# Routed-expert gate/up product rewritten as a three-term float32r split, with the parts made on ScalarE and VectorE

A Trainium2 kernel in raw Bass, reviewed for correctness before it was run.

## The reference

~~~python
import numpy as np
import jax
import jax.numpy as jnp
def _softmax(x, axis=-1):
    return jax.nn.softmax(x, axis=axis)
def _gelu(x):
    return jax.nn.gelu(x, approximate=True)
def _silu(x):
    return jax.nn.silu(x)
def _sigmoid(x):
    return jax.nn.sigmoid(x)
def _layernorm(x, axis=-1, eps=1e-05):
    m = jnp.mean(x, axis=axis, keepdims=True)
    v = jnp.var(x, axis=axis, keepdims=True)
    return (x - m) / jnp.sqrt(v + eps)
def _scatter_add(tgt, idx, src, axis=0):
    return tgt.at[idx].add(src)
def _segment_sum(src, seg, n):
    return jax.ops.segment_sum(src, seg, n)
kernel_name = 'mk_adaln_ffn_d1_seqx_r4_78fc6b'
def setup_inputs(seed: int=0):
    np.random.seed(seed)
    _w = jnp.asarray
    def _rec_inputs():
        import jax
        import jax.numpy as jnp
        _rk = jax.random.key(seed)
        x = 7.22e-05 + 1 * jax.random.normal(jax.random.fold_in(_rk, 1), (32, 256, 256), jnp.float32)
        _lenS = 256 - jax.random.randint(jax.random.fold_in(_rk, 7), (32,), 0, max(1, 256 // 4) + 1, jnp.int32)
        _lenS2 = 256 - jax.random.randint(jax.random.fold_in(_rk, 8), (32,), 0, max(1, 256 // 4) + 1, jnp.int32)
        cond_512 = 0.0061147 + 1.02565 * jax.random.normal(jax.random.fold_in(_rk, 11), (32, 128), jnp.float32)
        return (x, cond_512)
    x, cond_512 = _rec_inputs()
    def _L0_cond_setup():
        import jax, jax.numpy as jnp
        import numpy as np
        import math
        HEAD_NUM = 16
        EPS = 1e-08
        def modulated_linear(x, s, aff_w, aff_b, w, b):
            style = s @ aff_w.T + aff_b
            w_mod = w[None, :, :] * style[:, None, :]
            demod = jax.lax.rsqrt(jnp.sum(w_mod * w_mod, axis=2) + EPS)
            w_mod = w_mod * demod[:, :, None]
            return jnp.einsum('bni,boi->bno', x, w_mod) + b
        key = jax.random.key(seed)
        ks = jax.random.split(key, 6)
        B, N, F, S = (8, 256, 256, 128)
        return {'x': jax.random.normal(ks[0], (B, N, F), dtype=jnp.float32), 's': jax.random.normal(ks[1], (B, S), dtype=jnp.float32), 'k_aff_w': jax.random.normal(ks[2], (F, S), dtype=jnp.float32) * 0.02, 'k_aff_b': jnp.ones((F,), dtype=jnp.float32), 'k_w': jax.random.normal(ks[3], (F, F), dtype=jnp.float32) * 0.02, 'k_b': jnp.zeros((F,), dtype=jnp.float32), 'o_aff_w': jax.random.normal(ks[4], (F, S), dtype=jnp.float32) * 0.02, 'o_aff_b': jnp.ones((F,), dtype=jnp.float32), 'o_w': jax.random.normal(ks[5], (F, F), dtype=jnp.float32) * 0.02, 'o_b': jnp.zeros((F,), dtype=jnp.float32)}
    _L0_cond_all = _L0_cond_setup()
    _L0_cond_in = {k: v for k, v in _L0_cond_all.items() if k in ('k_aff_w', 'k_aff_b', 'k_w', 'k_b', 'o_aff_w', 'o_aff_b', 'o_w', 'o_b')}
    del _L0_cond_all
    def _L0_ffn_setup():
        import jax, jax.numpy as jnp
        import numpy as np
        B, S, H = (2, 512, 256)
        N, F, SF, K = (16, 256, 1024, 1)
        key = jax.random.key(seed)
        ks = jax.random.split(key, 7)
        std = 0.02
        return {'hidden_states': jax.random.normal(ks[0], (B, S, H), dtype=jnp.float32), 'router_w': jax.random.normal(ks[1], (N, H), dtype=jnp.float32) * std, 'gate_up_proj': jax.random.normal(ks[2], (N, H, 2 * F), dtype=jnp.float32) * std, 'down_proj': jax.random.normal(ks[3], (N, F, H), dtype=jnp.float32) * std, 'shared_gate_w': jax.random.normal(ks[4], (SF, H), dtype=jnp.float32) * std, 'shared_up_w': jax.random.normal(ks[5], (SF, H), dtype=jnp.float32) * std, 'shared_down_w': jax.random.normal(ks[6], (H, SF), dtype=jnp.float32) * std}
    _L0_ffn_all = _L0_ffn_setup()
    _L0_ffn_in = {k: v for k, v in _L0_ffn_all.items() if k in ('router_w', 'gate_up_proj', 'down_proj', 'shared_gate_w', 'shared_up_w', 'shared_down_w')}
    del _L0_ffn_all
    return {'x': x, 'cond_512': cond_512, 'L0_cond_k_aff_w': _L0_cond_in['k_aff_w'], 'L0_cond_k_aff_b': _L0_cond_in['k_aff_b'], 'L0_cond_k_w': _L0_cond_in['k_w'], 'L0_cond_k_b': _L0_cond_in['k_b'], 'L0_cond_o_aff_w': _L0_cond_in['o_aff_w'], 'L0_cond_o_aff_b': _L0_cond_in['o_aff_b'], 'L0_cond_o_w': _L0_cond_in['o_w'], 'L0_cond_o_b': _L0_cond_in['o_b'], 'L0_ffn_router_w': _L0_ffn_in['router_w'], 'L0_ffn_gate_up_proj': _L0_ffn_in['gate_up_proj'], 'L0_ffn_down_proj': _L0_ffn_in['down_proj'], 'L0_ffn_shared_gate_w': _L0_ffn_in['shared_gate_w'], 'L0_ffn_shared_up_w': _L0_ffn_in['shared_up_w'], 'L0_ffn_shared_down_w': _L0_ffn_in['shared_down_w']}
def reference(x, cond_512, L0_cond_k_aff_w, L0_cond_k_aff_b, L0_cond_k_w, L0_cond_k_b, L0_cond_o_aff_w, L0_cond_o_aff_b, L0_cond_o_w, L0_cond_o_b, L0_ffn_router_w, L0_ffn_gate_up_proj, L0_ffn_down_proj, L0_ffn_shared_gate_w, L0_ffn_shared_up_w, L0_ffn_shared_down_w):
    import jax
    import jax.numpy as jnp
    def _L0_cond_ref(x, s, k_aff_w, k_aff_b, k_w, k_b, o_aff_w, o_aff_b, o_w, o_b):
        import jax, jax.numpy as jnp
        import numpy as np
        import math
        HEAD_NUM = 16
        EPS = 1e-08
        def modulated_linear(x, s, aff_w, aff_b, w, b):
            style = s @ aff_w.T + aff_b
            w_mod = w[None, :, :] * style[:, None, :]
            demod = jax.lax.rsqrt(jnp.sum(w_mod * w_mod, axis=2) + EPS)
            w_mod = w_mod * demod[:, :, None]
            return jnp.einsum('bni,boi->bno', x, w_mod) + b
        B, N, F = x.shape
        H = HEAD_NUM
        D = F // H
        kx = modulated_linear(x, s, k_aff_w, k_aff_b, k_w, k_b)
        kx = kx.reshape(B, N, H, D)
        q = k = v = kx
        scores = jnp.einsum('bnhd,bnjd->bnhj', q, k) / math.sqrt(D)
        A = jax.nn.softmax(scores, axis=-1)
        out = jnp.einsum('bnhj,bnjd->bnhd', A, v).reshape(B, N, F)
        out = modulated_linear(out, s, o_aff_w, o_aff_b, o_w, o_b)
        return out
    def _L0_ffn_ref(hidden_states, router_w, gate_up_proj, down_proj, shared_gate_w, shared_up_w, shared_down_w):
        import jax, jax.numpy as jnp
        import numpy as np
        B, S, H = (2, 512, 256)
        N, F, SF, K = (16, 256, 1024, 1)
        b, s, h = hidden_states.shape
        hidden = hidden_states.reshape(-1, h)
        t = hidden.shape[0]
        logits = hidden @ router_w.T
        top_vals, top_idx = jax.lax.top_k(logits, K)
        scores = jnp.full_like(logits, -jnp.inf)
        scores = scores.at[jnp.arange(t)[:, None], top_idx].set(top_vals)
        scores = jax.nn.sigmoid(scores.astype(jnp.float32)).astype(hidden.dtype)
        routed_in = hidden[None, :, :] * scores.T[:, :, None]
        gate_up = jnp.einsum('nth,nhf->ntf', routed_in, gate_up_proj)
        gate, up = jnp.split(gate_up, 2, axis=-1)
        routed_out = jnp.einsum('ntf,nfh->nth', up * jax.nn.silu(gate), down_proj)
        expert_sum = routed_out.sum(axis=0)
        shared = jax.nn.silu(hidden @ shared_gate_w.T) * (hidden @ shared_up_w.T) @ shared_down_w.T
        return (shared + expert_sum).reshape(b, s, h)
    x = x + _L0_ffn_ref(_L0_cond_ref(x, cond_512, L0_cond_k_aff_w, L0_cond_k_aff_b, L0_cond_k_w, L0_cond_k_b, L0_cond_o_aff_w, L0_cond_o_aff_b, L0_cond_o_w, L0_cond_o_b), L0_ffn_router_w, L0_ffn_gate_up_proj, L0_ffn_down_proj, L0_ffn_shared_gate_w, L0_ffn_shared_up_w, L0_ffn_shared_down_w)
    return x
_drawn_inputs = setup_inputs
def setup_inputs(seed=0):
    import zlib
    import numpy as np
    out = dict(_drawn_inputs(seed))
    spreads = {'L0_cond_k_aff_b': (1.0, 0.6),
     'L0_cond_k_b': (0.0, 0.8),
     'L0_cond_o_aff_b': (1.0, 0.6),
     'L0_cond_o_b': (0.0, 0.8)}
    factors = {'cond_512': 5.259,
     'L0_cond_k_aff_w': 6.933,
     'L0_cond_o_aff_w': 7.462,
     'L0_ffn_router_w': 8.0,
     'L0_ffn_gate_up_proj': 8.0,
     'L0_ffn_down_proj': 8.0,
     'L0_ffn_shared_gate_w': 8.0,
     'L0_ffn_shared_up_w': 8.0,
     'L0_ffn_shared_down_w': 8.0}
    for name, (base, spread) in spreads.items():
        noise = np.random.default_rng([zlib.crc32(name.encode()), seed]).standard_normal(out[name].shape)
        drawn = base * np.exp(spread * noise) if base else spread * noise
        out[name] = jnp.asarray(drawn.astype(out[name].dtype))
    for name, factor in factors.items():
        out[name] = (out[name] * factor).astype(out[name].dtype)
    return out
~~~

## The kernel before

This version passed the check below.

Parts that the change does not touch are left out, as marked.

~~~python
from contextlib import ExitStack
import concourse.bass as bass
from concourse import mybir
F32 = mybir.dt.float32
F32R = mybir.dt.float32r
BF16 = mybir.dt.bfloat16
I32 = mybir.dt.int32
ALU = mybir.AluOpType
ACT = mybir.ActivationFunctionType
AX = mybir.AxisListType
P = 128
BATCH, SEQ, F = 32, 256, 256
COND = 128
HEADS, D = 16, 16
EXPERTS, EF = 16, 256
SF = 1024
TOKENS = BATCH * SEQ
KT = F // P
CHUNK = 512
TILES = CHUNK // P
CB = CHUNK // SEQ
NCHUNK = TOKENS // CHUNK
Q = 4
PAIRS = 16
JT = SF // P
NMOD = 6
ROUTED = TOKENS // P + EXPERTS
LEAD = 7
SPLITS = 4
UNROLL = 10
TABLE = EXPERTS * TOKENS + ROUTED * P
EMPTY = TOKENS
LATE_GU = 2
LATE_DOWN = 4
EPS = 1e-8
SCALE = 1.0 / D ** 0.5
C_ID = 0
C_TRI = C_ID + P
C_PAR = C_TRI + P
C_REV = C_PAR + 2
C_BASE = C_REV + EXPERTS
C_STEP = C_BASE + EXPERTS
C_TILE = C_STEP + TOKENS // P
C_TOK = C_TILE + ROUTED
C_END = C_TOK + TILES
ARENA = UNROLL * 2 * F + 8 * F + UNROLL * F
def build_program(nc, xT, x, condT, k_affT, k_wT, k_b, o_affT, o_wT, bias_cols, routerT,
                  gate_up, down, sh_gateT, sh_upT, sh_downT, consts, out):
    demod_rows = nc.dram_tensor("demod_rows", [BATCH, F], F32).ap()
    slot_table = nc.dram_tensor("slot_table", [TABLE, 1], I32).ap()
    rows = nc.dram_tensor("routed_rows", [TOKENS + 1, 2 * F], F32).ap()
    ctx = ExitStack()
    with ctx:
        def sb(name, shape, dt=F32):
            return ctx.enter_context(nc.sbuf_tensor("sb_" + name, shape, dt))
        made = {}
        passed = {nc.sync: "loads_passed", nc.gpsimd: "indirect_passed"}
        def sem(name):
            if name not in made:
                made[name] = ctx.enter_context(nc.semaphore(name))
            return made[name]
        def wait(eng, name, n):
            if not isinstance(n, int) or n > 0:
                eng.wait_ge(sem(name), n)
            if not isinstance(n, int) and eng in passed:
                eng.sem_inc(sem(passed[eng]), 1)
        cst = sb("consts", [P, C_END])
        tri = sb("tri", [P, P], BF16)
        ones = sb("ones", [P, P], BF16)
        wk = sb("wk", [P, KT, F])
        wo = sb("wo", [P, KT, F])
        turner = sb("turner", [P, 2 * (P + EXPERTS)])
        gate_hi = sb("gate_hi", [P, JT, KT, P], F32R)
        up_hi = sb("up_hi", [P, JT, KT, P], F32R)
        w_down = sb("w_down", [P, JT, F])
        gu_base = nc.sbuf_base
        e_gu = sb("e_gu", [P, EXPERTS, KT, 2 * EF])
        down_base = nc.sbuf_base
        e_down = sb("e_down", [P, EXPERTS, KT, F])
        gate_lo = nc.alloc_sbuf_tensor_at("sb_gate_lo", [P, JT, KT, P], F32R,
                                          offset=gu_base + (EXPERTS - LATE_GU) * KT * 2 * EF * 4)
        up_lo = nc.alloc_sbuf_tensor_at("sb_up_lo", [P, JT, KT, P], F32R,
                                        offset=down_base + (EXPERTS - LATE_DOWN) * KT * F * 4)
        bias_k = sb("bias_k", [P, F])
        bias_kp = sb("bias_kp", [P, 2, F])
        biases = sb("biases", [P, 3 * KT])
        mods = sb("mods", [P, NCHUNK, NMOD, CB])
        mod = sb("mod", [P, NMOD, CB])
        arena = sb("arena", [P, ARENA])
        taken = [0]
        def part(*shape):
            n = 1
            for m in shape:
# ... lines 94 to 98 left out
            if len(shape) > 1:
                ap = ap.rearrange(f"p ({' '.join(names)}) -> p {' '.join(names)}", **dict(zip(names[1:], shape[1:])))
            return ap
        xt = part(KT, CHUNK)
        wkb = part(CB, KT, F)
        kpad = part(HEADS, 2, D)
        keyT = part(2, 32 * HEADS)
        val = part(2, PAIRS * 32)
        keysum = part(2, PAIRS * HEADS)
        sc = part(32, HEADS)
        probT = part(2, PAIRS * 32)
        ot = part(D, 32)
        att = part(HEADS * D)
        aT = part(KT, CHUNK)
        demod_b = sb("demod_b", [P, CB, F])
        rowmax = sb("rowmax", [P, 32])
# ... lines 115 to 117 left out
        yT = sb("yT", [P, KT, CHUNK])
        y_hi = sb("y_hi", [P, KT, CHUNK], F32R)
        y_lo = sb("y_lo", [P, KT, CHUNK], F32R)
        silu = sb("silu", [P, 2, CHUNK])
        hid = sb("hid", [P, 2, CHUNK])
# ... lines 123 to 127 left out
        score = sb("score", [P, TILES])
        eq = sb("eq", [P, TILES, EXPERTS])
        pick = sb("pick", [P, TILES, EXPERTS])
        pickmax = sb("pickmax", [P, TILES])
        onehot = sb("onehot", [P, TILES, EXPERTS], BF16)
        rank = sb("rank", [P, TILES, EXPERTS])
        slotsel = sb("slotsel", [P, TILES, EXPERTS])
        slotf = sb("slotf", [P, TILES])
        slot = sb("slot", [P, TILES], I32)
        tokid = sb("tokid", [P, TILES], I32)
        count = sb("count", [P, EXPERTS])
        held = sb("held", [1, EXPERTS])
        ntile = sb("ntile", [1, EXPERTS])
        tend = sb("tend", [1, EXPERTS])
        which = sb("which", [1, ROUTED])
        first = sb("first", [1, ROUTED])
        within = sb("within", [1, ROUTED])
        offf = sb("offf", [1, ROUTED])
        wofff = sb("wofff", [1, ROUTED])
        off = sb("off", [1, ROUTED], I32)
        woff = sb("woff", [1, ROUTED], I32)
        idx = sb("idx", [P, UNROLL], I32)
        taken[0] = 0
        gat = part(UNROLL, 2 * F)
        rxT = part(2, KT * P)
        rsilu = part(2, EF)
        rhid = part(2, EF)
        rhT = part(2, KT * P)
        res = part(UNROLL, F)
        taken[0] = 0
        more = part(EXPERTS, TOKENS // P)[0:1]
        before = part(ROUTED, EXPERTS)[0:1]
        weighed = part(ROUTED, EXPERTS)[0:1]
        bank = [ctx.enter_context(nc.psum_tensor(f"bank{i}", [P, 512], F32)) for i in range(8)]
        ps_gate, ps_up, ps_sh0, ps_sh1, ps_k, ps_s, ps_o, ps_t = bank
        row_banks = (ps_s, ps_o, ps_t, ps_sh1)
        HALF = P + EXPERTS
        ident = cst[:, C_ID:C_ID + P]
        erev = cst[:, C_REV:C_REV + EXPERTS]
        parity = cst[:, C_PAR:C_PAR + 2]
        def modview(w0, w1):
            return mods[:, :, w0:w1, :]
        whole_gate, whole_up = (e_gu[:, 10 + 2 * n:12 + 2 * n, :, :].rearrange("p e k f -> p (e k f)")
                                .rearrange("p (k j o) -> p k j o", k=KT, j=JT) for n in range(2))
        block = ctx.enter_context(nc.Block())
        @block.sync
        def _(sp):
            sp.dma_start(cst[:, :], consts).then_inc(sem("consts_in"), 16)
            sp.dma_start(ot[:, :, :].rearrange("p d h -> p (d h)")[:, 0:BATCH], condT)\
                .then_inc(sem("cond_in"), 16)
            sp.dma_start(att[:, 0:F], k_affT).then_inc(sem("cond_in"), 16)
            sp.dma_start(sc[:, :, :].rearrange("p a b -> p (a b)")[:, 0:F], o_affT).then_inc(sem("cond_in"), 16)
            sp.dma_start(wk[:, :, :], k_wT.rearrange("(k p) o -> p k o", p=P)).then_inc(sem("wk_in"), 16)
            sp.dma_start(wo[:, :, :], o_wT.rearrange("(k p) o -> p k o", p=P)).then_inc(sem("wk_in"), 16)
            sp.dma_start(biases[:, :], bias_cols).then_inc(sem("bias_in"), 16)
            sp.dma_start(bias_k[:, :], k_b.partition_broadcast(P)).then_inc(sem("bias_in"), 16)
            sp.dma_start(xt[:, :, :], xT[0, :, :, :]).then_inc(sem("xt_in"), 16)
            sp.dma_start(whole_gate.rearrange("p k j o -> p k (j o)"), sh_gateT.rearrange("(k p) o -> p k o", p=P)).then_inc(sem("shared_in"), 16)
            sp.dma_start(whole_up.rearrange("p k j o -> p k (j o)"), sh_upT.rearrange("(k p) o -> p k o", p=P)).then_inc(sem("shared_in"), 16)
            sp.dma_start(w_down[:, :, :], sh_downT.rearrange("(j p) o -> p j o", p=P)).then_inc(sem("shared_in"), 16)
            sp.dma_start(turner[:, P:P + KT * EXPERTS].rearrange("p (k o) -> p k o", k=KT),
                         routerT.rearrange("(k p) o -> p k o", p=P)).then_inc(sem("shared_in"), 16)
            for lo in (0, P + KT * EXPERTS):
                sp.dma_start(turner[:, lo:lo + P], consts[:, C_ID:C_ID + P]).then_inc(sem("shared_in"), 16)
            sp.wait_ge(sem("fill_ready"), 2)
            fill = ys[:, :, :].rearrange("p t f -> p (t f)").bitcast(I32)
            whole = EXPERTS * TOKENS
            sp.dma_start(slot_table[0:whole, :].rearrange("(p t) o -> p (t o)", p=P), fill)\
                .then_inc(sem("filled"), 16)
            sp.dma_start(slot_table[whole:TABLE, :].rearrange("(p t) o -> p (t o)", p=P), fill[:, 0:ROUTED])\
                .then_inc(sem("filled"), 16)
            sp.dma_start(rows[TOKENS:TOKENS + 1, :], base[0:1, 0:2, :].rearrange("p t f -> p (t f)"))\
# ... lines 200 to 205 left out
            def load_slots(g, u):
                at = sp.value_load(off[0:1, bass.ds(UNROLL * g + u, 1)], min_val=0, max_val=TABLE - P)
                wait(sp, f"res_out{u}", 16 * g)
                sp.dma_start(idx[:, u:u + 1], slot_table[bass.ds(at, P), :]).then_inc(sem(f"idx_in{u}"), 16)
            def load_slots_first():
                sp.wait_ge(sem("list_ready"), 2)
                sp.wait_ge(sem("slots_out"), 16 * TILES * NCHUNK)
                for u in range(UNROLL):
                    load_slots(0, u)
            def load_experts(lo, n, wide, deep):
                if wide:
                    sp.dma_start(e_gu[:, bass.ds(lo, n), :, :].rearrange("p e k f -> p (e k) f"),
                                 gate_up[bass.ds(lo, n), :, :].rearrange("e (k p) f -> p (e k) f", p=P))\
                        .then_inc(sem("expert_in"), 16)
                if deep:
                    sp.dma_start(e_down[:, bass.ds(lo, n), :, :].rearrange("p e k f -> p (e k) f"),
                                 down[bass.ds(lo, n), :, :].rearrange("e (k p) f -> p (e k) f", p=P))\
                        .then_inc(sem("expert_in"), 16)
            def chunk(it, att_on, ffn_on, ahead, wide=False, deep=False):
                if ffn_on:
                    wait(sp, "base_out", 16 * (it - 1))
                    sp.dma_start(base[:, :, :], x[bass.ds((it - 1) * TILES, TILES), :, :].rearrange("t p f -> p t f"))\
                        .then_inc(sem("residual_in"), 16)
                if ahead:
                    wait(sp, "wkb_ready", it + 1)
                    sp.dma_start(demod_b[:, :, :],
                                 demod_rows[bass.ds((it + 1) * CB, CB), :].partition_broadcast(P))\
                        .then_inc(sem("demod_in"), 16)
                if ffn_on:
# ... lines 235 to 267 left out
        def _(pool):
# ... lines 269 to 291 left out
            last = ROUTED // UNROLL - 1
            def step(g, u, last_body):
                if not (last_body and u + LEAD >= UNROLL):
                    gather(g + (u + LEAD) // UNROLL, (u + LEAD) % UNROLL)
# ... lines 296 to 309 left out
        def _(pe):
# ... lines 311 to 389 left out
            def shared_gate(f, j):
# ... lines 391 to 393 left out
                wait(pe, "silu_ready", JT * f + j)
                product(ps_gate, gate_hi, gate_lo, j).then_inc(sem("gate_done"), 1)
            def shared_up(f, j):
                wait(pe, "hid_ready", JT * f + j)
                product(ps_up, up_hi, up_lo, j).then_inc(sem("up_done"), 1)
            def shared_out(f, j):
                wait(pe, "hid_ready", JT * f + j + 1)
# ... lines 401 to 409 left out
            def route_in(f):
# ... lines 411 to 413 left out
                for t in range(TILES):
                    if t == TILES - 1:
                        wait(pe, "base_ready", 2 * f - 1)
                    for k in range(KT):
                        last = mm(row_banks[t][:, k * P:(k + 1) * P + EXPERTS], yT[:, k, t * P:(t + 1) * P],
                                  turner[:, k * HALF:(k + 1) * HALF], start=(k == 0),
                                  stop=(k == KT - 1), skip_group_check=True)
                    last.then_inc(sem("yrow_done"), 1)
            def route_rank(f):
# ... lines 423 to 425 left out
                oh = onehot[:, :, :].rearrange("p t e -> p (t e)")
                at = 2 * HALF
                mm(ps_t[:, at:at + width], tri[:, :], oh, start=True, stop=False, skip_group_check=True)
                for t in range(TILES - 1):
                    lo = (t + 1) * EXPERTS
                    mm(ps_t[:, at + lo:at + width], ones[:, :], oh[:, 0:width - lo], start=False, stop=False,
                       skip_group_check=True)
                for t in range(TILES):
                    last = mm(ps_t[:, at + width:at + width + EXPERTS], ones[:, :], oh[:, t * EXPERTS:(t + 1) * EXPERTS],
                              start=False, stop=(t == TILES - 1), skip_group_check=True)
                last.then_inc(sem("rank_done"), 1)
# ... lines 437 to 448 left out
                    if ffn_on:
                        shared_up(f, j)
                    if att_on:
                        if 2 <= j <= TILES + 1:
                            attend(it, j - 2)
                        if 3 <= j <= TILES + 2:
                            turn(it, j - 3)
                    if ffn_on:
                        if j == 1:
                            route_rank(f)
                        if j >= 1:
                            shared_out(f, j - 1)
                if att_on:
                    out_linear(it)
                if ffn_on:
                    shared_out(f, JT - 1)
            chunk(0, True, False)
            pe.wait_ge(sem("shared_in"), 96)
            pe.wait_ge(sem("weights_hi"), 2 * SPLITS)
            pe.wait_ge(sem("weights_lo"), 2 * SPLITS)
            chunk(1, True, True)
            with pe.Fori(2, NCHUNK) as it:
                chunk(it, True, True)
            chunk(NCHUNK, False, True)
            pe.wait_ge(sem("expert_in"), 16 * (2 * EXPERTS - LATE_GU - LATE_DOWN + 4))
            pe.wait_ge(sem("list_ready"), 2)
            pe.wait_ge(sem("base_ready"), 2 * NCHUNK)
            pe.wait_ge(sem("ys_ready"), TILES * NCHUNK)
            gu_flat = e_gu[:, :, :, :].rearrange("p e k f -> p (e k f)")
            dn_flat = e_down[:, :, :, :].rearrange("p e k f -> p (e k f)")
            def routed(g, u, first_body, last_body):
                i = UNROLL * g + u
                if not (last_body and u == UNROLL - 1):
                    n = u + 1
                    wait(pe, f"gat_in{n % UNROLL}", 16 * (g + 1 + n // UNROLL))
                    wait(pe, "rxT_ready", i)
                    for k in range(KT):
                        last = nc.tensor.transpose(bank[n % 2][:, k * P:(k + 1) * P],
                                                   gat[:, n % UNROLL, k * P:(k + 1) * P], ident)
                    last.then_inc(sem("rx_done"), 1)
                at = pe.value_load(woff[0:1, bass.ds(i, 1)], min_val=0, max_val=(EXPERTS - 1) * KT * F)
                wait(pe, "rxT_ready", i + 1)
                wait(pe, "rhid_ready", i - 1)
                for k in range(KT):
                    last = mm(bank[2 + u % 2][:, :], rxT[:, u % 2, k * P:(k + 1) * P],
                              gu_flat[:, bass.ds(at * 2 + k * 2 * EF, 2 * EF)], start=(k == 0), stop=(k == KT - 1))
                last.then_inc(sem("rgu_done"), 1)
                if not (first_body and u < 2):
                    routed_down(i - 2, u)
                if not (first_body and u < 1):
                    routed_turn(i - 1, u - 1)
            def routed_down(i, u):
                at = pe.value_load(woff[0:1, bass.ds(i, 1)], min_val=0, max_val=(EXPERTS - 1) * KT * F)
                wait(pe, "rhT_ready", i + 1)
                wait(pe, "res_ready", i - 1)
                for k in range(KT):
                    last = mm(bank[4 + u % 2][:, 0:F], rhT[:, u % 2, k * P:(k + 1) * P],
                              dn_flat[:, bass.ds(at + k * F, F)], start=(k == 0), stop=(k == KT - 1))
                last.then_inc(sem("rdown_done"), 1)
            def routed_turn(i, u):
                wait(pe, "rhid_ready", i + 1)
                wait(pe, "rhT_ready", i - 1)
                for k in range(KT):
                    last = nc.tensor.transpose(bank[6 + u % 2][:, k * P:(k + 1) * P],
                                               rhid[:, u % 2, k * P:(k + 1) * P], ident)
                last.then_inc(sem("rh_done"), 1)
            pe.wait_ge(sem("gat_in0"), 16)
            for k in range(KT):
                last = nc.tensor.transpose(bank[0][:, k * P:(k + 1) * P], gat[:, 0, k * P:(k + 1) * P], ident)
            last.then_inc(sem("rx_done"), 1)
            for u in range(UNROLL):
                routed(0, u, True, False)
            with pe.Fori(1, ROUTED // UNROLL - 1) as g:
                for u in range(UNROLL):
                    routed(g, u, False, False)
            for u in range(UNROLL):
                routed(ROUTED // UNROLL - 1, u, False, True)
            routed_down(ROUTED - 2, 0)
            routed_turn(ROUTED - 1, 1)
            routed_down(ROUTED - 1, 1)
        @block.scalar
        def _(act):
            dk = sc[0:BATCH, :, :].rearrange("p a b -> p (a b)")
            act.wait_ge(sem("sumsq_eps"), 1)
            nc.scalar.activation(dk[:, F:2 * F], dk[:, 0:F], ACT.Sqrt).then_inc(sem("sqrt_k"), 1)
            act.wait_ge(sem("sumsq_eps"), 2)
            nc.scalar.activation(aT[:, 1, 0:KT * BATCH], aT[:, 0, 0:KT * BATCH], ACT.Sqrt).then_inc(sem("sqrt_o"), 1)
            def aT_copy(it, t):
                wait(act, "turn_done", TILES * it + t + 1)
                if t == 0:
                    wait(act, "y_done", KT * it)
                    wait(act, "mod_ready", it + 1)
                for k in range(KT):
                    ins = nc.scalar.activation(aT[:, k, t * P:(t + 1) * P], ps_t[:, k * P:(k + 1) * P], ACT.Copy,
                                               scale=mod[:, KT + k, t // (TILES // CB):t // (TILES // CB) + 1])
                ins.then_inc(sem("aT_ready"), 1)
            def exps(it, t):
                wait(act, "s_taken", TILES * it + t + 1)
                nc.scalar.activation(sc[:, :, :], sc[:, :, :], ACT.Exp, scale=SCALE).then_inc(sem("exp_ready"), 1)
            def yT_copy(it):
                for o in range(KT):
                    wait(act, "y_done", KT * it + o + 1)
                    if o == 0:
                        wait(act, "up_done", JT * it)
                    for b in range(CB):
                        bk = (ps_k, ps_t)[o]
                        nc.scalar.activation(yT[:, o, b * SEQ:(b + 1) * SEQ], bk[:, b * SEQ:(b + 1) * SEQ],
                                             ACT.Identity, bias=biases[:, 2 * KT + o:2 * KT + o + 1],
                                             scale=mod[:, 2 * KT + o, b:b + 1]).then_inc(sem("yT_ready"), 1)
                    wait(act, "yT_ready", KT * CB * it + CB * (o + 1))
                    nc.scalar.activation(y_hi[:, o, :], yT[:, o, :], ACT.Copy).then_inc(sem("y_hi_ready"), 1)
            def weight_high():
                act.wait_ge(sem("shared_in"), 96)
                for n in range(SPLITS):
                    js = slice(n * JT // SPLITS, (n + 1) * JT // SPLITS)
                    for whole, hi in ((whole_gate, gate_hi), (whole_up, up_hi)):
                        nc.scalar.activation(hi[:, js, :, :].rearrange("p j k o -> p k j o"), whole[:, :, js, :],
                                             ACT.Copy)\
                            .then_inc(sem("weights_hi"), 1)
            def silus(f, j):
                wait(act, "gate_done", JT * f + j + 1)
                wait(act, "hid_ready", JT * f + j - 1)
                nc.scalar.activation(silu[:, j % 2, :], ps_gate[:, :], ACT.Silu).then_inc(sem("silu_ready"), 1)
            def score_exp(f):
                wait(act, "top_ready", f + 1)
                nc.scalar.activation(expt[:, :], top[:, :], ACT.Exp, scale=-1.0).then_inc(sem("expt_ready"), 1)
            def ys_copy(f):
                wait(act, "score_ready", f + 1)
                wait(act, "ys_out", 16 * f)
                for t in range(TILES):
                    wait(act, "yrow_done", TILES * f + t + 1)
                    nc.scalar.activation(ys[:, t, :].rearrange("p (k f) -> p k f", k=KT),
                                         row_banks[t][:, 0:2 * HALF].rearrange("p (k c) -> p k c", k=KT)[:, :, 0:P],
                                         ACT.Copy, scale=score[:, t:t + 1]).then_inc(sem("ys_ready"), 1)
            def chunk(it, att_on, ffn_on):
                f = it - 1
                for j in range(JT):
                    if ffn_on:
                        if j == 0:
                            score_exp(f)
                        silus(f, j)
                        if j == 0:
                            ys_copy(f)
                    if att_on and 1 <= j <= TILES:
                        exps(it, j - 1)
                    if att_on and 3 <= j <= TILES + 2:
                        aT_copy(it, j - 3)
                if att_on:
                    yT_copy(it)
            weight_high()
            chunk(0, True, False)
            act.wait_ge(sem("filled"), 48)
            chunk(1, True, True)
            with act.Fori(2, NCHUNK) as it:
                chunk(it, True, True)
            chunk(NCHUNK, False, True)
            def rxT_copy(i, u):
                wait(act, "rx_done", i + 1)
                wait(act, "rgu_done", i - 1)
                nc.scalar.activation(rxT[:, u % 2, :], bank[u % 2][:, 0:KT * P], ACT.Copy)\
                    .then_inc(sem("rxT_ready"), 1)
            def routed(g, u, first_body, last_body):
                i = UNROLL * g + u
                if not (last_body and u == UNROLL - 1):
                    rxT_copy(i + 1, u + 1)
                wait(act, "rgu_done", i + 1)
                wait(act, "rhid_ready", i - 1)
                nc.scalar.activation(rsilu[:, u % 2, :], bank[2 + u % 2][:, 0:EF], ACT.Silu)\
                    .then_inc(sem("rsilu_ready"), 1)
                if not (first_body and u < 1):
                    rhT_copy(i - 1, u - 1)
            def rhT_copy(i, u):
                wait(act, "rh_done", i + 1)
                wait(act, "rdown_done", i - 1)
                nc.scalar.activation(rhT[:, u % 2, :], bank[6 + u % 2][:, 0:KT * P], ACT.Copy)\
                    .then_inc(sem("rhT_ready"), 1)
            rxT_copy(0, 0)
            for u in range(UNROLL):
                routed(0, u, True, False)
            with act.Fori(1, ROUTED // UNROLL - 1) as g:
                for u in range(UNROLL):
                    routed(g, u, False, False)
            for u in range(UNROLL):
                routed(ROUTED // UNROLL - 1, u, False, True)
            rhT_copy(ROUTED - 1, 1)
        @block.vector
        def _(dve):
            v = nc.vector
            dve.wait_ge(sem("consts_in"), 16)
            v.tensor_copy(tri[:, :], cst[:, C_TRI:C_TRI + P]).then_inc(sem("tri_ready"), 1)
            v.tensor_copy(count[:, :], cst[:, C_BASE:C_BASE + EXPERTS]).then_inc(sem("count_ready"), 1)
            v.tensor_copy(tokid[:, :], cst[:, C_TOK:C_TOK + TILES]).then_inc(sem("tokid_ready"), 1)
            dve.wait_ge(sem("style_done"), 1)
            dve.wait_ge(sem("bias_in"), 32)
            for w in range(2 * KT):
                v.tensor_scalar(mods[:, :, w, :], ps_k[:, w * BATCH:(w + 1) * BATCH]
                                .rearrange("p (c b) -> p c b", b=CB), biases[:, w:w + 1], None, ALU.add)\
                    .then_inc(sem("styles_ready"), 1)
            dve.wait_ge(sem("styles_ready"), 2 * KT)
            sq = kpad[:, :, :, :].rearrange("p h s d -> p (h s d)")[:, 0:2 * KT * BATCH]\
                .rearrange("p (w c b) -> p w c b", w=2 * KT, b=CB)
# ... lines 650 to 666 left out
            def newton(name, ready, total, root, t, dest):
# ... lines 668 to 677 left out
                dve.wait_ge(sem(name), 4)
                return v.tensor_tensor(dest, a if len(dest.shape) == 2 else a.rearrange("p (c b) -> p c b", b=CB),
                                       b if len(dest.shape) == 2 else b.rearrange("p (c b) -> p c b", b=CB), ALU.mult)
            newton("newton_k", "sqrt_k", dk[:, 0:F], dk[:, F:2 * F], tmp, dk[:, F:2 * F]).then_inc(sem("demod_k"), 1)
            for o in range(KT):
                cols = slice(o * BATCH, (o + 1) * BATCH)
                newton(f"newton_o{o}", "sqrt_o", do_[:, cols], so_[:, cols],
                       probT[:, 1, 2 * o * BATCH:2 * (o + 1) * BATCH], mods[:, :, 2 * KT + o, :])\
# ... lines 686 to 727 left out
            def soft(it, t):
# ... lines 729 to 734 left out
                v.tensor_tensor(sc[:, :, :], scores, rowmax[:, :].unsqueeze(2).to_broadcast([P, 32, HEADS]),
                                ALU.subtract).then_inc(sem("s_taken"), 1)
            def soft_turn(it, t):
                wait(dve, "exp_ready", TILES * it + t + 1)
# ... lines 739 to 838 left out
            def list_tiles(j):
                if j == 1:
                    dve.wait_ge(sem("count_ready"), NCHUNK + 1)
                    NK = TOKENS // P
                    link(v.tensor_tensor(held[:, :], count[0:1, :], cst[0:1, C_BASE:C_BASE + EXPERTS], ALU.subtract))
                    link(v.tensor_tensor(more[:, :, :], held[:, :].unsqueeze(2).to_broadcast([1, EXPERTS, NK]),
                                         cst[0:1, C_STEP:C_STEP + NK].unsqueeze(1).to_broadcast([1, EXPERTS, NK]),
# ... lines 846 to 849 left out
                if j == 2:
                    link(v.tensor_tensor(before[:, :, :], tend[:, :].unsqueeze(1).to_broadcast([1, ROUTED, EXPERTS]),
                                         numbers.unsqueeze(2).to_broadcast([1, ROUTED, EXPERTS]), ALU.is_le))
                if j == 3:
                    link(v.tensor_reduce(which[:, :], before[:, :, :], AX.X, ALU.add))
                    link(v.tensor_tensor(weighed[:, :, :], before[:, :, :],
                                         ntile[:, :].unsqueeze(1).to_broadcast([1, ROUTED, EXPERTS]), ALU.mult))
                if j == 4:
                    link(v.tensor_reduce(first[:, :], weighed[:, :, :], AX.X, ALU.add))
                    link(v.tensor_tensor(within[:, :], numbers, first[:, :], ALU.subtract))
                    link(v.tensor_scalar(within[:, :], within[:, :], float(P), None, ALU.mult))
                    link(v.scalar_tensor_tensor(offf[:, :], which[:, :], float(TOKENS), within[:, :], ALU.mult,
                                                ALU.add))
                    v.tensor_copy(off[:, :], offf[:, :]).then_inc(sem("list_ready"), 1)
                    link(v.tensor_scalar(wofff[:, :], which[:, :], float(EXPERTS - 1), float(KT * F), ALU.min,
                                         ALU.mult))
                    v.tensor_copy(woff[:, :], wofff[:, :]).then_inc(sem("list_ready"), 1)
            def chunk(it, att_on, ffn_on, first_ffn=False):
                f = it - 1
                if ffn_on:
                    split_y(f)
                    if not first_ffn:
                        sum_rows(f - 1)
                if att_on:
# ... lines 874 to 877 left out
                for j in range(JT):
                    if not ffn_on and j >= JT - SPLITS:
                        weight_low(j - JT + SPLITS)
                    if att_on:
                        if 1 <= j <= TILES:
                            soft(it, j - 1)
                        if j < TILES:
                            keys(it, j)
                    if ffn_on:
                        hidden(f, j)
                    if att_on and 1 <= j <= TILES:
                        soft_turn(it, j - 1)
                    if ffn_on and j == 1:
                        place(f, first_ffn)
                    if att_on and 2 <= j <= TILES + 1:
                        normalise(it, j - 2)
                    if not att_on:
                        list_tiles(j)
            chunk(0, True, False)
            dve.wait_ge(sem("filled"), 48)
            chunk(1, True, True, True)
            with dve.Fori(2, NCHUNK) as it:
                chunk(it, True, True)
            chunk(NCHUNK, False, True)
            sum_rows(NCHUNK - 1)
            def rhidden(g, u, first_body):
                i = UNROLL * g + u
                wait(dve, "rgu_done", i + 1)
                wait(dve, "rsilu_ready", i + 1)
                wait(dve, "rh_done", i - 1)
                v.tensor_tensor(rhid[:, u % 2, :], bank[2 + u % 2][:, EF:2 * EF], rsilu[:, u % 2, :], ALU.mult)\
                    .then_inc(sem("rhid_ready"), 1)
                if not (first_body and u < 2):
                    result(i - 2, u - 2, g if u >= 2 else g - 1)
            def result(i, u, g):
                wait(dve, "rdown_done", i + 1)
                wait(dve, f"res_out{u % UNROLL}", 16 * g)
                v.tensor_tensor(res[:, u % UNROLL, :], bank[4 + u % 2][:, 0:F], gat[:, u % UNROLL, F:2 * F], ALU.add)\
                    .then_inc(sem("res_ready"), 1)
            for u in range(UNROLL):
                rhidden(0, u, True)
            with dve.Fori(1, ROUTED // UNROLL) as g:
                for u in range(UNROLL):
                    rhidden(g, u, False)
            for u in (UNROLL - 2, UNROLL - 1):
                result(ROUTED - UNROLL + u, u, ROUTED // UNROLL - 1)
NAMES = ["xT", "x", "condT", "k_affT", "k_wT", "k_b", "o_affT", "o_wT", "bias_cols", "routerT",
         "gate_up", "down", "sh_gateT", "sh_upT", "sh_downT", "consts"]
def constants(np):
    c = np.zeros((P, C_END), np.float32)
    i = np.arange(P)
    c[:, C_ID:C_ID + P] = np.eye(P)
    c[:, C_TRI:C_TRI + P] = i[:, None] < i[None, :]
    c[:, C_PAR:C_PAR + 2] = i[:, None] % 2 == np.arange(2)[None, :]
    c[:, C_REV:C_REV + EXPERTS] = EXPERTS - np.arange(EXPERTS)
    c[:, C_BASE:C_BASE + EXPERTS] = TOKENS * np.arange(EXPERTS)
    c[:, C_STEP:C_STEP + TOKENS // P] = P * np.arange(TOKENS // P)
    c[:, C_TILE:C_TILE + ROUTED] = np.arange(ROUTED)
    c[:, C_TOK:C_TOK + TILES] = i[:, None] + P * np.arange(TILES)[None, :]
    return c
def kernel(x, cond_512, L0_cond_k_aff_w, L0_cond_k_aff_b, L0_cond_k_w, L0_cond_k_b, L0_cond_o_aff_w,
           L0_cond_o_aff_b, L0_cond_o_w, L0_cond_o_b, L0_ffn_router_w, L0_ffn_gate_up_proj, L0_ffn_down_proj,
           L0_ffn_shared_gate_w, L0_ffn_shared_up_w, L0_ffn_shared_down_w):
    import numpy as np
    import concourse.bacc as bacc
    from concourse.bass_utils import run_bass_kernel_spmd
    flat = np.ascontiguousarray(x).reshape(TOKENS, F)
    data = dict(
# ... lines 946 to 958 left out
    for name in NAMES:
        a = np.ascontiguousarray(data[name])
        arrays["in_" + name] = a
        args.append(nc.dram_tensor("in_" + name, a.shape, mybir.dt.from_np(a.dtype), kind="ExternalInput").ap())
    out = nc.dram_tensor("out_rows", (TOKENS, F), F32, kind="ExternalOutput").ap()
    build_program(nc, *args, out)
    r = run_bass_kernel_spmd(nc, [arrays], core_ids=[0])
    return r.results[0]["out_rows"].reshape(BATCH, SEQ, F)
~~~

## The change

The routed phase multiplied gathered rows by the gate/up weights in plain fp32. The change splits both operands into float32r high and low parts, as the shared FFN already does, and accumulates hi·hi + hi·lo + lo·hi. ScalarE makes the high parts and VectorE makes the low parts one routed tile ahead of TensorE. The parts live in `y_hi`, `y_lo`, `gate_hi` and `up_hi`, which are idle by then, so `rxT` disappears and the arena shrinks.

~~~diff
--- before.py
+++ after.py
@@ -31,8 +31,9 @@
 TABLE = EXPERTS * TOKENS + ROUTED * P
 EMPTY = TOKENS
 LATE_GU = 2
 LATE_DOWN = 4
+EXPERTS_IN = 16 * (2 * EXPERTS - LATE_GU - LATE_DOWN + 4)
 EPS = 1e-8
 SCALE = 1.0 / D ** 0.5
 C_ID = 0
 C_TRI = C_ID + P
@@ -42,9 +43,9 @@
 C_STEP = C_BASE + EXPERTS
 C_TILE = C_STEP + TOKENS // P
 C_TOK = C_TILE + ROUTED
 C_END = C_TOK + TILES
-ARENA = UNROLL * 2 * F + 8 * F + UNROLL * F
+ARENA = UNROLL * 2 * F + 6 * F + UNROLL * F
 def build_program(nc, xT, x, condT, k_affT, k_wT, k_b, o_affT, o_wT, bias_cols, routerT,
                   gate_up, down, sh_gateT, sh_upT, sh_downT, consts, out):
     demod_rows = nc.dram_tensor("demod_rows", [BATCH, F], F32).ap()
     slot_table = nc.dram_tensor("slot_table", [TABLE, 1], I32).ap()
@@ -148,13 +149,14 @@
         woff = sb("woff", [1, ROUTED], I32)
         idx = sb("idx", [P, UNROLL], I32)
         taken[0] = 0
         gat = part(UNROLL, 2 * F)
-        rxT = part(2, KT * P)
         rsilu = part(2, EF)
         rhid = part(2, EF)
         rhT = part(2, KT * P)
         res = part(UNROLL, F)
+        rx_hi, rx_lo = (w[:, :, :].rearrange("p k (u t) -> p (k u) t", t=KT * P) for w in (y_hi, y_lo))
+        gu_hi, gu_lo = (w[:, :, :, :].rearrange("p (u j) k o -> p u (j k o)", u=2) for w in (gate_hi, up_hi))
         taken[0] = 0
         more = part(EXPERTS, TOKENS // P)[0:1]
         before = part(ROUTED, EXPERTS)[0:1]
         weighed = part(ROUTED, EXPERTS)[0:1]
@@ -169,8 +171,12 @@
             return mods[:, :, w0:w1, :]
         whole_gate, whole_up = (e_gu[:, 10 + 2 * n:12 + 2 * n, :, :].rearrange("p e k f -> p (e k f)")
                                 .rearrange("p (k j o) -> p k j o", k=KT, j=JT) for n in range(2))
         block = ctx.enter_context(nc.Block())
+        gu_flat = e_gu[:, :, :, :].rearrange("p e k f -> p (e k f)")
+        def gate_up_of(eng, i):
+            at = eng.value_load(woff[0:1, bass.ds(i, 1)], min_val=0, max_val=(EXPERTS - 1) * KT * F)
+            return gu_flat[:, bass.ds(at * 2, KT * 2 * EF)]
         @block.sync
         def _(sp):
             sp.dma_start(cst[:, :], consts).then_inc(sem("consts_in"), 16)
             sp.dma_start(ot[:, :, :].rearrange("p d h -> p (d h)")[:, 0:BATCH], condT)\
@@ -469,30 +475,31 @@
             chunk(1, True, True)
             with pe.Fori(2, NCHUNK) as it:
                 chunk(it, True, True)
             chunk(NCHUNK, False, True)
-            pe.wait_ge(sem("expert_in"), 16 * (2 * EXPERTS - LATE_GU - LATE_DOWN + 4))
+            pe.wait_ge(sem("expert_in"), EXPERTS_IN)
             pe.wait_ge(sem("list_ready"), 2)
             pe.wait_ge(sem("base_ready"), 2 * NCHUNK)
             pe.wait_ge(sem("ys_ready"), TILES * NCHUNK)
-            gu_flat = e_gu[:, :, :, :].rearrange("p e k f -> p (e k f)")
             dn_flat = e_down[:, :, :, :].rearrange("p e k f -> p (e k f)")
             def routed(g, u, first_body, last_body):
                 i = UNROLL * g + u
                 if not (last_body and u == UNROLL - 1):
                     n = u + 1
                     wait(pe, f"gat_in{n % UNROLL}", 16 * (g + 1 + n // UNROLL))
-                    wait(pe, "rxT_ready", i)
+                    wait(pe, "rx_lo_ready", i)
                     for k in range(KT):
                         last = nc.tensor.transpose(bank[n % 2][:, k * P:(k + 1) * P],
                                                    gat[:, n % UNROLL, k * P:(k + 1) * P], ident)
                     last.then_inc(sem("rx_done"), 1)
-                at = pe.value_load(woff[0:1, bass.ds(i, 1)], min_val=0, max_val=(EXPERTS - 1) * KT * F)
-                wait(pe, "rxT_ready", i + 1)
+                wait(pe, "rx_lo_ready", i + 1)
+                wait(pe, "gu_lo_ready", i + 1)
                 wait(pe, "rhid_ready", i - 1)
                 for k in range(KT):
-                    last = mm(bank[2 + u % 2][:, :], rxT[:, u % 2, k * P:(k + 1) * P],
-                              gu_flat[:, bass.ds(at * 2 + k * 2 * EF, 2 * EF)], start=(k == 0), stop=(k == KT - 1))
+                    xk, wk_ = slice(k * P, (k + 1) * P), slice(k * 2 * EF, (k + 1) * 2 * EF)
+                    for n, (xs, ws) in enumerate(((rx_hi, gu_hi), (rx_hi, gu_lo), (rx_lo, gu_hi))):
+                        last = mm(bank[2 + u % 2][:, :], xs[:, u % 2, xk], ws[:, u % 2, wk_],
+                                  start=(k == 0 and n == 0), stop=(k == KT - 1 and n == 2))
                 last.then_inc(sem("rgu_done"), 1)
                 if not (first_body and u < 2):
                     routed_down(i - 2, u)
                 if not (first_body and u < 1):
@@ -601,17 +608,23 @@
             chunk(1, True, True)
             with act.Fori(2, NCHUNK) as it:
                 chunk(it, True, True)
             chunk(NCHUNK, False, True)
-            def rxT_copy(i, u):
+            def gu_high(i, u):
+                weights = gate_up_of(act, i)
+                wait(act, "rgu_done", i - 1)
+                act.sem_inc(sem("weights_passed"), 1)
+                nc.scalar.activation(gu_hi[:, u % 2, :], weights, ACT.Copy).then_inc(sem("gu_hi_ready"), 1)
+            def rx_high(i, u):
                 wait(act, "rx_done", i + 1)
                 wait(act, "rgu_done", i - 1)
-                nc.scalar.activation(rxT[:, u % 2, :], bank[u % 2][:, 0:KT * P], ACT.Copy)\
-                    .then_inc(sem("rxT_ready"), 1)
+                nc.scalar.activation(rx_hi[:, u % 2, :], bank[u % 2][:, 0:KT * P], ACT.Copy)\
+                    .then_inc(sem("rx_hi_ready"), 1)
             def routed(g, u, first_body, last_body):
                 i = UNROLL * g + u
                 if not (last_body and u == UNROLL - 1):
-                    rxT_copy(i + 1, u + 1)
+                    gu_high(i + 1, u + 1)
+                    rx_high(i + 1, u + 1)
                 wait(act, "rgu_done", i + 1)
                 wait(act, "rhid_ready", i - 1)
                 nc.scalar.activation(rsilu[:, u % 2, :], bank[2 + u % 2][:, 0:EF], ACT.Silu)\
                     .then_inc(sem("rsilu_ready"), 1)
@@ -621,9 +634,12 @@
                 wait(act, "rh_done", i + 1)
                 wait(act, "rdown_done", i - 1)
                 nc.scalar.activation(rhT[:, u % 2, :], bank[6 + u % 2][:, 0:KT * P], ACT.Copy)\
                     .then_inc(sem("rhT_ready"), 1)
-            rxT_copy(0, 0)
+            act.wait_ge(sem("list_ready"), 2)
+            act.wait_ge(sem("expert_in"), EXPERTS_IN)
+            gu_high(0, 0)
+            rx_high(0, 0)
             for u in range(UNROLL):
                 routed(0, u, True, False)
             with act.Fori(1, ROUTED // UNROLL - 1) as g:
                 for u in range(UNROLL):
@@ -899,10 +915,20 @@
             with dve.Fori(2, NCHUNK) as it:
                 chunk(it, True, True)
             chunk(NCHUNK, False, True)
             sum_rows(NCHUNK - 1)
-            def rhidden(g, u, first_body):
+            def parts_low(i, u):
+                weights = gate_up_of(dve, i)
+                wait(dve, "gu_hi_ready", i + 1)
+                v.tensor_tensor(gu_lo[:, u % 2, :], weights, gu_hi[:, u % 2, :].bitcast(F32), ALU.subtract)\
+                    .then_inc(sem("gu_lo_ready"), 1)
+                wait(dve, "rx_hi_ready", i + 1)
+                v.tensor_tensor(rx_lo[:, u % 2, :], bank[u % 2][:, 0:KT * P], rx_hi[:, u % 2, :].bitcast(F32),
+                                ALU.subtract).then_inc(sem("rx_lo_ready"), 1)
+            def rhidden(g, u, first_body, last_body):
                 i = UNROLL * g + u
+                if not (last_body and u == UNROLL - 1):
+                    parts_low(i + 1, u + 1)
                 wait(dve, "rgu_done", i + 1)
                 wait(dve, "rsilu_ready", i + 1)
                 wait(dve, "rh_done", i - 1)
                 v.tensor_tensor(rhid[:, u % 2, :], bank[2 + u % 2][:, EF:2 * EF], rsilu[:, u % 2, :], ALU.mult)\
@@ -913,13 +939,17 @@
                 wait(dve, "rdown_done", i + 1)
                 wait(dve, f"res_out{u % UNROLL}", 16 * g)
                 v.tensor_tensor(res[:, u % UNROLL, :], bank[4 + u % 2][:, 0:F], gat[:, u % UNROLL, F:2 * F], ALU.add)\
                     .then_inc(sem("res_ready"), 1)
+            dve.wait_ge(sem("expert_in"), EXPERTS_IN)
+            parts_low(0, 0)
             for u in range(UNROLL):
-                rhidden(0, u, True)
-            with dve.Fori(1, ROUTED // UNROLL) as g:
+                rhidden(0, u, True, False)
+            with dve.Fori(1, ROUTED // UNROLL - 1) as g:
                 for u in range(UNROLL):
-                    rhidden(g, u, False)
+                    rhidden(g, u, False, False)
+            for u in range(UNROLL):
+                rhidden(ROUTED // UNROLL - 1, u, False, True)
             for u in (UNROLL - 2, UNROLL - 1):
                 result(ROUTED - UNROLL + u, u, ROUTED // UNROLL - 1)
 NAMES = ["xT", "x", "condT", "k_affT", "k_wT", "k_b", "o_affT", "o_wT", "bias_cols", "routerT",
          "gate_up", "down", "sh_gateT", "sh_upT", "sh_downT", "consts"]
~~~

## The check

The check is the build for the chip, then a run in the instruction-level simulator with its race detector on. The run must end, and the outputs must be finite and agree with the reference within bounds. The ways it can end:

A. it passes
B. a data race: two accesses to the same memory (SBUF, PSUM or DRAM) that nothing orders, a PSUM bank conflict among them
C. a semaphore race: a wait that different increments can meet, or an increment or clear that is not ordered with a wait and can change what the wait sees
D. deadlock or hang: instructions wait on each other for ever, whether the build finds the cycle, the simulator stops, or the run times out
E. NaN or inf turns up in an output or on the way
F. wrong values: finite, but they differ from the reference by more than the check allows
G. a read of memory that was never written or still holds another tile's data, or an access out of bounds
H. the build refuses the kernel: no space, an operand or instruction that the hardware rules do not allow, or a check of the builder such as low-precision accumulation
I. the chip stops the program with an error

## The review, before the run

**Reuse of the shared-phase buffers.**
- `gu_hi` is `gate_hi`, last read by `shared_gate(15, 7)`. ACT writes it only after `silus(15, 7)` waited for `gate_done` 128.
- `gu_lo` is `up_hi`. VectorE writes it after `hidden(15, 7)`, which consumes the last `ps_up` product.
- `rx_hi` is `y_hi`, written after `rx_done`. TensorE increments that behind all its shared matmuls, and matmuls complete in order. `rx_lo` follows through `rx_hi_ready`.

**Double buffering, tile i.**
- `gu_high(i)` and `rx_high(i)` wait for `rgu_done` ≥ i-1, so the product of tile i-2, which used the same half, is finished.
- That product had itself waited for `rx_lo_ready` and `gu_lo_ready` ≥ i-1, so VectorE's reads of the old high parts are over too.
- `parts_low(i)` waits for `gu_hi_ready` and `rx_hi_ready` ≥ i+1, which carries the same guarantee to the low halves.
- Parity holds across trips because UNROLL is 10.

**PSUM.** The transpose of tile i+1 enters `bank[(u+1) % 2]` after `wait(pe, "rx_lo_ready", i)`. ACT and VectorE have then both finished tile i-1 in that bank, and VectorE reads it only after ACT. Banks 2 to 7 keep their old waits. The six matmuls have one start (k=0, n=0) and one stop (k=1, n=2).

**Counts.** `gu_high`, `rx_high` and `parts_low` each run once before the loops and 79 times inside, giving 80 increments. TensorE's largest wait is 80. VectorE's body is now static trip 0, loop 1 to 6, static trip 7. The look-ahead is skipped at u=9 of the last trip.

**Deadlock.** Product i needs `parts_low(i)`, issued at the head of `rhidden(i-1)`. That needs `rx_done` i+1, which TensorE gives in `routed(i-1)` before product i-1, and `rgu_done` i-1. ACT needs the same events ahead of its silu of i-1. No cycle appears. The added `expert_in` waits follow `sum_rows(NCHUNK - 1)` and ACT's last chunk. TensorE already waited for that total, so no load depends on routed work.

**`woff` on VectorE.** ACT waits for `list_ready`, but VectorE calls `value_load` without it. The write comes at j=4, before `hidden(15, 5..7)`. `shared_up(15, 7)` waits for `hid_ready`, and it reads `up_lo`, which lies under the late down experts. Their load must follow that read, so `expert_in` 480 comes after the `woff` write. The late-load lines are not shown, but the overlay forces this order.

**Indices.** The offset is at most 15·512·2 = 15360, and adding 1024 gives 16384, the exact width of `gu_flat`. `gate_hi` regroups to [P, 2, 1024] and `y_hi` to [P, 4, 256], both contiguous. The `woff` index stays below 80.

**Arena.** The routed layout needs 5120+512+512+512+2560 = 9216 words, exactly the new ARENA. The attention parts shown sum to 8448. The shifted `rsilu`, `rhid`, `rhT` and `res` lie over attention buffers finished one chunk earlier.

**Numerics and dtypes.** The subtraction through `.bitcast(F32)` leaves the rest of the mantissa for the low part, and only lo·lo is dropped. Routing decisions come from `yT` and do not change. Both matmul operands are float32r, written as float32r. VectorE reads at most one PSUM operand per instruction, within the limit in the Trainium skill's "PSUM — Partial Sum Buffer", and its two-SBUF subtraction starts both inputs at partition 0.

**Least trusted place.** `gu_high` puts `act.sem_inc(sem("weights_passed"), 1)` between a register-valued wait and an instruction with a register-held address. `parts_low` has the same pair on VectorE with no separator. If the builder refuses that combination, the build fails there. TensorE in the earlier version already placed a register-valued wait directly before a matmul with a dynamic moving operand, which makes a general prohibition unlikely.

Chances: A 76%, B 6%, C 2%, D 3%, E 1%, F 2%, G 1%, H 8%, I 1%.

Forecast: A

## The result

The version passed the check.

## Why

No run with a part left out is shown. What decides is one pass before the change and one after. Each "slip" below is reasoned and not run.

**Shared buffers reused.** `gu_hi` is `gate_hi`. ACT comes to `gu_high(0, 0)` after `silus(15, 7)`, which waited for `gate_done` 128, so the last `shared_gate` has finished. `gu_lo` is `up_hi`, first written after `wait(dve, "gu_hi_ready", i + 1)` and after `hidden(15, 7)`, whose body is left out. `rx_hi` and `rx_lo` are written only after `rx_done`, which TensorE gives behind all its shared matmuls.

**First tile.** ACT now reads the expert weights in `e_gu` itself. `gu_high(0, 0)` has no `rx_done` wait, and its `rgu_done` wait is skipped, since `wait` skips an int of 0 or less. Of the lines shown, only `act.wait_ge(sem("expert_in"), EXPERTS_IN)` (16·30 = 480) orders that read after the loads, with `list_ready` for `woff`. Without the `expert_in` wait, tile 0 would read weights that no line shown on ACT orders. Later tiles are covered a second time, because `rx_high(0, 0)` waits for `rx_done` and TensorE had waited for `expert_in`.

**Two halves.** In ACT's order `routed(i-1)` waits for `rgu_done` ≥ i ahead of its silu, and `gu_high(i+1)` follows it. Product i-1, the last reader of that half, is therefore done. It had itself waited for `gu_lo_ready` and `rx_lo_ready` ≥ i, so VectorE had finished reading the old high parts.

**PSUM banks 0 and 1.** VectorE is now a second reader of each transpose. TensorE writes tile i+1 after `wait(pe, "rx_lo_ready", i)`, so both readers of tile i-1 are done. Product i-1 had already waited for the same `rx_lo_ready` ≥ i earlier in TensorE's order, so putting `rx_hi_ready` there would not by itself have let the transpose meet VectorE's subtraction in that bank; the wait states the order where the bank is written. Asking for i + 2 there would have hung, because `parts_low(i+1)` needs this same transpose.

**Accumulation.** Six matmuls share one group: `start=(k == 0 and n == 0)`. With `start=(k == 0)` alone, the second and third terms of k = 0 would overwrite instead of add, and the hi·hi and hi·lo products of k = 0 would be lost.

**Counts.** ROUTED is 80 and UNROLL is 10. `parts_low` runs 1 + 10 + 60 + 9 = 80 times; `gu_high` and `rx_high` do the same. TensorE's largest wait on `gu_lo_ready` and `rx_lo_ready` is 80. The last VectorE trip had to leave the loop, since there is no tile for an 81st `parts_low`: `woff` has 80 entries and `gu_hi_ready` ends at 80.

**Space and index.** The routed arena is 5120 + 1536 + 2560 = 9216, the new `ARENA`. The largest `gu_flat` end is 15360 + 1024 = 16384, its exact width.

**Not settled.** VectorE reads `woff` for tile 0 without waiting for `list_ready`; later reads follow `gu_hi_ready` ≥ 1, which lies behind ACT's `list_ready` wait. For tile 0 the order comes through `expert_in` and the late load over `up_lo`, whose lines are left out. The size of the remaining error, and whether `act.sem_inc(sem("weights_passed"), 1)` is needed, are not shown.

## On a chip

The pass leaves open whether the chip rounds float32r as the simulator does, and whether VectorE's register-valued wait directly before an instruction with a register-held address behaves the same there; nothing shown covers either. If an ordering on banks 0 and 1 were missed, overlapping accesses on the chip could raise an error and return wrong data, as the Trainium skill's "PSUM — Partial Sum Buffer" states; by the code, the `rx_done`, `rx_hi_ready` and `rx_lo_ready` waits keep the routed accesses there apart.

## The review in hindsight

The forecast was right. The step that decided it was following each half back through the product: "That product had itself waited for `rx_lo_ready` and `gu_lo_ready` ≥ i-1, so VectorE's reads of the old high parts are over too." Together with the PSUM step and the count of 80, it closed the race and hang suspicions by lines of code.

The place it trusted least, a register-valued wait next to a register-held address, proved acceptable to the build. Its support was an older TensorE pattern, which by itself says little about ACT or VectorE; the 8% on H left room for that.

Two points could be sharper. The `woff` worry was argued for VectorE as a whole, though it concerns only the read for tile 0, because `parts_low(0, 0)` already waits for `gu_hi_ready` after that read. The `rgu_done` wait inside `gu_high` was credited with protecting the halves, while ACT's own silu wait in the trip before already gives the same bound.

## What to carry to other kernels

When an engine becomes a second reader of a PSUM bank, check that the writer's next write is ordered after both readers (here VectorE's semaphore covers ACT too, because VectorE reads after ACT), counting waits the writer has already met, and check that neither reader needs the write being held back. When work moves to other engines, list for each new reader which wait orders its first access; later trips are often covered by the pipeline, the first one may not be. When one product becomes several terms in one accumulation group, check that start is set on the first matmul issued and on no other, and count the look-ahead in the last trip.
